# A change to a kernel

A Trainium2 kernel in raw Bass. Each change is traced through the code before it is run; then its result is given, and at the end why.

## The inputs

From the reference program:

~~~python
kernel_name = 'mk_adaln_d1_jaxref_r4_4acef3'
_drawn_inputs = setup_inputs
def setup_inputs(seed: int=0):
    np.random.seed(seed)
    _w = jnp.asarray
    def _L0_attn_setup():
        import jax, jax.numpy as jnp
        import numpy as np
        import math
        D_MODEL = 512
        NUM_HEADS = 16
        HEAD_DIM = D_MODEL // NUM_HEADS
        key = jax.random.key(seed)
        k_x, k_wqkv, k_bqkv, k_wo, k_bo = jax.random.split(key, 5)
        B, S = (2, 512)
        scale = 1.0 / math.sqrt(D_MODEL)
        return {'x': jax.random.normal(k_x, (B, S, D_MODEL), dtype=jnp.float32), 'w_qkv': jax.random.normal(k_wqkv, (3 * D_MODEL, D_MODEL), dtype=jnp.float32) * scale, 'b_qkv': jax.random.normal(k_bqkv, (3 * D_MODEL,), dtype=jnp.float32) * 0.01, 'w_out': jax.random.normal(k_wo, (D_MODEL, D_MODEL), dtype=jnp.float32) * scale, 'b_out': jax.random.normal(k_bo, (D_MODEL,), dtype=jnp.float32) * 0.01}
    _L0_attn_in = _L0_attn_setup()
    def _L0_ffn_setup():
        import jax, jax.numpy as jnp
        import numpy as np
        H = 512
        F = 352
        E = 64
        TOP_K = 6
        CAP = 128
        SCALE = 1.0
        F_SH = 2 * F
        B, S = (1, 512)
        key = jax.random.key(seed)
        ks = jax.random.split(key, 8)
        s = 0.02
        return {'hidden_states': jax.random.normal(ks[0], (B, S, H), jnp.float32), 'gate_w': jax.random.normal(ks[1], (E, H), jnp.float32) * s, 'w_gate': jax.random.normal(ks[2], (E, H, F), jnp.float32) * s, 'w_up': jax.random.normal(ks[3], (E, H, F), jnp.float32) * s, 'w_down': jax.random.normal(ks[4], (E, F, H), jnp.float32) * s, 'sh_gate': jax.random.normal(ks[5], (F_SH, H), jnp.float32) * s, 'sh_up': jax.random.normal(ks[6], (F_SH, H), jnp.float32) * s, 'sh_down': jax.random.normal(ks[7], (H, F_SH), jnp.float32) * s}
    _L0_ffn_in = _L0_ffn_setup()
    _L0_c = _w((lambda *s: np.random.randn(*s).astype(np.float32) * 0.05)(2, 512))
    _L0_wmod = _w((lambda *s: np.random.randn(*s).astype(np.float32) * 0.05)(512, 6 * 512) * 512 ** (-0.5))
    _d = {'L0_attn_x': _L0_attn_in['x'], 'L0_attn_w_qkv': _L0_attn_in['w_qkv'], 'L0_attn_b_qkv': _L0_attn_in['b_qkv'], 'L0_attn_w_out': _L0_attn_in['w_out'], 'L0_attn_b_out': _L0_attn_in['b_out'], 'L0_ffn_gate_w': _L0_ffn_in['gate_w'], 'L0_ffn_w_gate': _L0_ffn_in['w_gate'], 'L0_ffn_w_up': _L0_ffn_in['w_up'], 'L0_ffn_w_down': _L0_ffn_in['w_down'], 'L0_ffn_sh_gate': _L0_ffn_in['sh_gate'], 'L0_ffn_sh_up': _L0_ffn_in['sh_up'], 'L0_ffn_sh_down': _L0_ffn_in['sh_down'], 'L0_c': _L0_c, 'L0_wmod': _L0_wmod}
    _x0 = _d['L0_attn_x']
    _d['L0_attn_x'] = jax.random.normal(jax.random.fold_in(jax.random.key(seed), 1), (2, 1024, 512), dtype=_x0.dtype)
    del _x0
    return _d
def setup_inputs(seed=0):
    import zlib
    import numpy as np
    out = dict(_drawn_inputs(seed))
    spreads = {}
    factors = {'L0_attn_b_qkv': 8.0,
     'L0_attn_b_out': 8.0,
     'L0_ffn_gate_w': 8.0,
     'L0_ffn_w_gate': 8.0,
     'L0_ffn_w_up': 8.0,
     'L0_ffn_w_down': 8.0,
     'L0_ffn_sh_gate': 4.014,
     'L0_ffn_sh_up': 3.924,
     'L0_ffn_sh_down': 3.919}
    for name, (base, spread) in spreads.items():
        noise = np.random.default_rng([zlib.crc32(name.encode()), seed]).standard_normal(out[name].shape)
        drawn = base * np.exp(spread * noise) if base else spread * noise
        out[name] = jnp.asarray(drawn.astype(out[name].dtype))
    for name, factor in factors.items():
        out[name] = (out[name] * factor).astype(out[name].dtype)
    return out
~~~

## The kernel

This version passes the check below. Parts that the changes do not touch are left out, as marked.

~~~python
from contextlib import ExitStack
import concourse.bass as bass
from concourse import mybir
P = 128
F32 = mybir.dt.float32
F32R = mybir.dt.float32r
BF16 = mybir.dt.bfloat16
U32 = mybir.dt.uint32
ACT = mybir.ActivationFunctionType
ALU = mybir.AluOpType
AX_X = mybir.AxisListType.X
B, S, D = 2, 1024, 512
T = B * S
KD = D // P
NT = T // P
TB = S // P
H, HD = 16, 32
HG = P // HD
NG = H // HG
GT = 4
GN = GT * P
NGRP = T // GN
HB = S // GN
E, F, TOPK, CAP = 64, 352, 6, 128
FC = -(-F // P)
FR = F - (FC - 1) * P
HALVES = 2
TD = T + P
EPS = 1e-5
SCALE = float(HD) ** -0.5
MASKED = 1e30
DROPPED = float(1 << 20)
SA, CA, GA, SB, CB, GB = range(6)
START, DSTART = 1, 16
UNROLL = 4
class Arena:
    def __init__(self, tensor, words):
        self.tensor, self.words, self.used = tensor, words, 0
    def carve(self, shape, dt=F32):
# ... lines 40 to 46 left out
        assert self.used <= self.words, (self.used, self.words)
        if dt is not F32:
            v = v.bitcast(dt)
        if len(shape) == 3:
# ... lines 51 to 54 left out
def build(nc, x, wqkv, bqkv, wo, bo, gatew, wgu, wd, shgu, shd, c, wmod, out):
    x_rows = x.rearrange("(t p) d -> p t d", p=P)
    out_rows = out.rearrange("(t p) d -> p t d", p=P)
    h2_dram = nc.dram_tensor("h2_dram", [TD, D], F32, kind="Internal").ap()
    ga_dram = nc.dram_tensor("ga_dram", [P, D], F32, kind="Internal").ap()
    oT_dram = nc.dram_tensor("oT_dram", [D, T], F32, kind="Internal").ap()
    slot_dram = nc.dram_tensor("slot_dram", [CAP * E, 2], F32, kind="Internal").ap()
    h2_rows = h2_dram.rearrange("(t p) d -> p t d", p=P)
    half_rows = out.rearrange("(n p) d -> p n d", p=P // B)
    oT_cols = oT_dram.rearrange("(k p) t -> p k t", p=P)
    with ExitStack() as ctx:
        def sb(name, shape, dt=F32, scope=ctx):
            return scope.enter_context(nc.sbuf_tensor(name, shape, dt))
        def sem(name):
            return ctx.enter_context(nc.semaphore(name))
        def wait_alone(eng, what, value):
            eng.wait_ge(what, value)
            eng.nop(nofuse=True)
        psum = ctx.enter_context(nc.psum_tensor("psum", [P, 8, 512], F32))
        ident = sb("ident", [P, P])
# ... lines 75 to 81 left out
        rowsB = sb("rowsB", [P, 3, B, D])
        bq = sb("bq", [P, 3, NG])
        iota_e = sb("iota_e", [P, E])
        tile_tok = sb("tile_tok", [P, NT])
        dest_u = [sb(f"dest_u{u}", [P, GT, TOPK], U32) for u in range(2)]
        entry = [sb(f"entry{u}", [P, GT, TOPK, 2]) for u in range(2)]
        HOME = -(-nc.sbuf_base // 64) * 64
        def at(offset, name, shape, dt=F32):
            return nc.alloc_sbuf_tensor_at(name, shape, dt, offset=HOME + offset)
        KB = 1024
# ... lines 92 to 102 left out
        HALF = P // B
# ... lines 104 to 136 left out
        MODS = (SA, CA, GA, CB, SB, GB)
        COLS = (SA, CA, GA)
        ROWS = (CB, SB, GB)
        FIXES = {}
        for m in MODS:
            FIXES[m] = max(FIXES.values(), default=0) + {CA: 1, CB: 1, GA: 4, GB: 4}.get(m, 0)
        H_BANKS = 4
        V_BANKS = (4, 5)
        TURN_BANK = 7
# ... lines 146 to 149 left out
        N_BASED = T // HALF
        N_ROWS = len(ROWS) * B * B
# ... lines 152 to 167 left out
        rden_T = carve([P, 2, P])
        bqs = carve([P, NG])
        oS = carve([P, B, S])
        bqs_ready = sem("bqs_ready")
# ... lines 172 to 179 left out
        SP_HEADS, POOL_HEADS = range(HG // 2 + 1), range(HG // 2 + 1, HG)
# ... lines 181 to 186 left out
        rb_copied = sem("rb_copied")
        o_done = sem("o_done")
        o_stored = [sem("o_stored0"), sem("o_stored1")]
        BANKS = (4, 5)
        O_BANK = 6
        P_BANK = 7
        units = [(i, h) for i in range(TB) for h in range(HG)]
        NU = len(units)
        uses, of_unit = [], []
        for n, (i, h) in enumerate(units):
            of_unit.append([])
            for j0 in range(0, i + 1, 4):
                of_unit[-1].append(len(uses))
                uses.append((i, h, j0))
        assert len(uses) % 2 == 0
        PER = len(uses) // 2
        PROJ = [("q", 0), ("q", 1), ("k", 0), ("k", 1), ("v", 0), ("v", 1), ("vt", 0), ("vt", 1)]
        NP = len(PROJ)
        SPLITS = 4
        PIECES = {0: (0, 2), 1: (4, 6), 2: (8, 10), 3: (12, 14), 4: (16, 20), 5: (22, 26), 6: (28,), 7: (30,)}
        at_unit = {n: (p, piece) for p, ns in PIECES.items() for piece, n in enumerate(ns)}
        ends = {ns[-1]: p for p, ns in PIECES.items()}
        DMAS = 2 * 16
        def use_no(it, m):
            return it * PER + m // 2
        def p_bank(r, p):
            return O_BANK if isinstance(r, int) and r == 0 and p % 2 else P_BANK
        def emptied(r, p):
            return r * (NP // 2) + p // 2 + 1
        def s_bank(n):
            return psum[:, 2 * (n % 2):2 * (n % 2) + 2, :].rearrange("p a b -> p (a b)")
        def pairs(step):
            def run(eng):
                with eng.Fori(0, NG - 1) as g:
                    for b in range(B):
                        step(g, b, False)
                for b in range(B):
                    step(NG - 1, b, b == B - 1)
            return run
        def successor(g, b):
            return (g, 1) if b == 0 else (g + 1, 0)
        def empty_proj(eng, mine, r, p, g, b):
            if p % 2 != mine:
                return
            eng.wait_ge(p_ready, r * NP + p + 1)
            kind, n = PROJ[p]
            src = psum[:, p_bank(r, p), :]
            half = slice(n * GN, (n + 1) * GN)
            def project(dst, part, scale, bias):
                bias = bias[:, g:g + 1] if isinstance(g, int) else bias[:, bass.ds(g, 1)]
                if mine == 0:
                    return nc.scalar.activation(dst, src, ACT.Identity, bias=bias, scale=scale)
                return nc.vector.tensor_scalar(dst, src, scale, bias, ALU.mult, ALU.add)
            if kind in ("q", "k"):
                part = "qk".index(kind)
                args = (part, (-SCALE, 1.0)[part], (bqs, bq[:, 1, :])[part])
                project(part_lo[part][:, half], *args).then_inc(p_free[mine], 1)
            elif kind == "v":
                project(vT[:, half], 2, 1.0, bq[:, 2, :]).then_inc(p_free[mine], 1)
            else:
                dst = v[b][:, n * 4:n * 4 + 4, :].rearrange("p a b -> p (a b)")
                ins = nc.scalar.copy(dst, src) if mine == 0 else nc.vector.tensor_copy(dst, src)
                ins.then_inc(p_free[mine], 1)
        def empty_unit(eng, mine, it, m):
            i, h, j0 = uses[m]
            if m % 2 != mine:
                return
            eng.wait_ge(t_ready[mine], use_no(it, m) + 1)
            w = (min(i + 1, j0 + 4) - j0) * P
            if i >= 2:
                eng.wait_ge(pv_done, it * TB + i - 1)
            dst = pT[:, i % 2, h, j0 * P:j0 * P + w]
            src = psum[:, BANKS[mine], 0:w]
            ins = nc.scalar.copy(dst, src) if mine == 0 else nc.vector.tensor_copy(dst, src)
            ins.then_inc(t_free[mine], 1)
        def split(eng, vector, done, r, p):
            part, n = "qk".index(PROJ[p][0]), PROJ[p][1]
            half = slice(n * GN, (n + 1) * GN)
            wait_alone(eng, p_free[p % 2], emptied(r, p))
            vector.tensor_copy(part_hi[part][:, half].bitcast(F32R), part_lo[part][:, half]).then_inc(done[0], 1)
            wait_alone(eng, done[0], first_or(r, p) + 1)
            vector.tensor_tensor(part_lo[part][:, half], part_lo[part][:, half], part_hi[part][:, half],
                                 ALU.subtract).then_inc(done[1], 1)
        def first_or(r, p):
            return p if isinstance(r, int) and r == 0 else (r - 1) * SPLITS + p
        def lay_parts(eng, done, splits, b, laid, heads=range(HG)):
            for part, buf, which in ((0, qs[b], (0, 0, 1, 1)), (1, ks[b], (0, 1, 0, 1))):
                eng.wait_ge(done, splits + 2 * (part + 1))
                for h in heads:
                    for row, lo in enumerate(which):
                        src = (part_lo if lo else part_hi)[part]
                        eng.dma_start(buf[row * HD:(row + 1) * HD, h, :].bitcast(F32),
                                      src[h * HD:(h + 1) * HD, :]).then_inc(laid, 16)
        NW = KD * 2 * F
        WORDS = NW + FC * D
        HOT_W = GT * TOPK * E
        WB = 3
        XB = 6
        AB = 4
        NI = E + NT
        FIRST, LAST = 8, 2
        BETWEEN = NT - FIRST - LAST
        order = [("shared", t) for t in range(FIRST)]
        for e in range(E):
            order.append(("routed", e))
            if (e + 1) * BETWEEN // E > e * BETWEEN // E and e + 1 < E:
                order.append(("shared", FIRST + e * BETWEEN // E))
        order += [("shared", t) for t in range(len(order) - E, NT)]
        assert sorted(n for kind, n in order if kind == "shared") == list(range(NT)) and len(order) == NI
        def item(m):
            return order[m]
# ... lines 298 to 305 left out
        def shared_before(m):
            return sum(item(i)[0] == "shared" for i in range(m))
# ... lines 308 to 310 left out
        sh_raw = [at((128 + 34 * q) * KB, f"sh_raw{q}", [P, WORDS]) for q in range(HALVES)]
        xe = [at(int(o * KB), f"xe{u}", [P, D]) for u, o in enumerate((187.25, 92, 179, 181, 183, 185))]
        slots = at(189 * KB + 256, "slots", [P, E, 2])
        slot_tok = at(189 * KB + 768, "slot_tok", [P, E], U32)
        def gu_of(buf):
            return buf[:, 0:NW].rearrange("p (k f) -> p k f", k=KD)
        def wd_of(buf):
            return buf[:, NW:WORDS].rearrange("p (k d) -> p k d", k=FC)
        PIECES_OF_W = ((P, slice(0, NW)), (P, slice(NW, NW + (FC - 1) * D)), (FR, slice(NW + (FC - 1) * D, WORDS)))
# ... lines 320 to 350 left out
        BESIDE = {}
# ... lines 352 to 357 left out
        def four(kind, it):
            return [(kind, it, n) for n in range(4)]
        AFTER = [("pos", 0, 0), ("lg", 1, 0), *four("op", 2), ("op", 3, 0), ("op", 3, 1), ("pos", 1, 0), ("op", 3, 2),
                 ("op", 3, 3)]
        AFTER_BANKS = (5, 4, 7, 0, 1, 2, 3, 5, 6, 7, 0)
        WITH_PASS = {0: [*four("th", 2), ("lg", 2, 0)], 2: [("pos", 2, 0)], 4: [*four("th", 3), ("lg", 3, 0)],
                     6: [("pos", 3, 0)]}
        WITH_BANKS = (5, 7, 4)
        SCATTER_AT = {0: 1, 1: 2, 3: 3}
        ROUTED_AT = 5
# ... lines 368 to 375 left out
        ALL_P = 2 * NG * NP
        ALL_U = 2 * NG * NU
        LAST_IT = 2 * NG - 1
# ... lines 379 to 410 left out
        placed = [sem("placed0"), sem("placed1")]
        def wait_for(eng, what, value):
            if value > 0:
                eng.wait_ge(what, value)
        def load_gu(eng, buf, gu_rows, done):
            eng.dma_start(gu_of(buf), gu_rows.rearrange("p (k f) -> p k f", k=KD)).then_inc(done, 16)
        def load_wd(eng, buf, wd_rows, done):
            eng.dma_start(wd_of(buf)[:, 0:FC - 1, :],
                          wd_rows[0:(FC - 1) * P, :].rearrange("(k p) d -> p k d", p=P)).then_inc(done, 16)
            eng.dma_start(wd_of(buf)[0:FR, FC - 1, :], wd_rows[(FC - 1) * P:F, :]).then_inc(done, 16)
        def gather(pool, m):
            if m >= NI:
# ... lines 423 to 430 left out
            pool.indirect_dma_start(
                out=xe[m % XB][:, :], out_offset=None, in_=h2_dram,
                in_offset=bass.IndirectOffsetOnAxis(ap=slot_tok[:, n:n + 1], axis=0),
                bounds_check=TD - 1, oob_is_err=True).then_inc(xe_in[m % XB], 16)
        words4 = AB * D + 4 * F
# ... lines 436 to 465 left out
        PRODUCTS = ((0, 0), (0, 1), (1, 0))
        FULL_AND_REST = ((P, slice(0, FC - 1)), (FR, slice(FC - 1, FC)))
        SHARED_D = 6
        def hidden_T(rows, ks):
            return psum[0:rows, 1, ks.start * P:ks.stop * P].rearrange("p (k c) -> p k c", c=P)
        def next_item(n):
            if n < 0:
                return 0
            return passes[n][0] + 1 if last_unit[passes[n][0]] == n and passes[n][0] + 1 < NI else None
        def d_bank(m):
            kind, e = item(m)
            return SHARED_D if kind == "shared" else 4 + e % 2
        def last_in_bank(m):
            same = [i for i in range(m) if d_bank(i) == d_bank(m)]
            return same[-1] if same else None
        with nc.Block() as block:
            @block.sync
            def _(sp):
                sp.dma_start(cT, c).then_inc(c_in, 16)
                def load_mod(n):
                    sp.dma_start(wm[n][:, :, :], wmod[MODS[n]]).then_inc(wm_in[n], 16)
                def load_rows(g):
                    sp.dma_start(xs1[g // HB][:, g % HB * GT:(g % HB + 1) * GT, :],
                                 x_rows[:, g * GT:(g + 1) * GT, :]).then_inc(x_in[g], 16)
# ... lines 490 to 513 left out
                def load_w(g):
                    sp.dma_start(wg[:, :, :], wqkv[g].rearrange("p (a c) -> p a c", c=P)).then_inc(wg_in, 16)
                def load_oT(it):
                    sp.dma_start(oT[it % 2][:, :, :], oT_cols[:, 0:KD - 1, it * GN:(it + 1) * GN])\
                        .then_inc(oT_in[it % 2], 16)
                def load_x(it):
                    sp.dma_start(xs[it % 2][:, :, :], out_rows[:, it * GT:(it + 1) * GT, :])\
                        .then_inc(x3_in[it % 2], 16)
                def store_x1(it):
                    sp.wait_ge(x1_done, it * GT + GT)
                    sp.dma_start(out_rows[:, it * GT:(it + 1) * GT, :], xs[it % 2][:, :, :]).then_inc(out_base[it], 16)
                def store_h2(it):
                    sp.wait_ge(h2_ready, it * GT + GT)
                    sp.dma_start(h2_rows[:, it * GT:(it + 1) * GT, :], h2[:, :, :]).then_inc(h2_out[it], 16)
                def beside_last():
                    sp.wait_ge(p_ready, ALL_P)
                    def load_wo(b):
                        sp.dma_start(woG[b][:, :, :], wo).then_inc(wo_in[b], 16)
                        for part in range(B):
                            sp.dma_start(gaB[part * HALF:(part + 1) * HALF, b, :],
                                         ga_dram[b * HALF:(b + 1) * HALF, :]).then_inc(wo_in[b], 16)
                    load_wo(0)
                    load_oT(0)
                    sp.wait_ge(based, 16 * N_BASED)
                    sp.wait_ge(s_ready, LAST_IT * NU)
                    load_x(0)
                    load_oT(1)
                    load_x(1)
                    load_wo(1)
                    sp.dma_start(gw[:, :, :], gatew).then_inc(w3_in, 16)
                    sp.wait_ge(y_mm, GT)
                    load_oT(2)
                    store_x1(0)
                    sp.wait_ge(y_mm, 2 * GT)
                    load_oT(3)
                    store_h2(0)
                    sp.wait_ge(out_base[0], 16)
                    load_x(2)
                    store_x1(1)
                    store_h2(1)
                    sp.wait_ge(out_base[1], 16)
                    load_x(3)
                def step(g, b, last):
                    it = g * B + b
                    if not last:
                        lay_parts(sp, split_next[1], it * SPLITS, successor(g, b)[1],
                                  parts_in[successor(g, b)[1]])
                    if b == 0 and not isinstance(g, int):
                        sp.wait_ge(p_ready, (it + 1) * NP + 6)
                        load_w(g + 1)
                    if last:
                        beside_last()
                    sp.wait_ge(o_done, START + it * TB + TB)
                    if isinstance(g, int):
                        return
                    sp.dma_start(oT_cols[:, bass.ds(g, 1), b * S:(b + 1) * S].rearrange("p a t -> p (a t)"),
                                 oS[:, b, :]).then_inc(o_stored[b], 16)
                for b in range(B):
                    sp.sem_inc(o_stored[b], DSTART)
                lay_parts(sp, split_first[1], 0, 0, parts_first[0], SP_HEADS)
                keep_mod_rows()
                for b in range(B):
                    sp.dma_start(out[b * S:(b + 1) * S, :], x[b * S:(b + 1) * S, :]).then_inc(x_copied, 16)
                sp.wait_ge(const_v, 5)
                sp.wait_ge(const_g, 7)
                sp.dma_start(slot_dram.rearrange("(p e) w -> p e w", e=E), empty[:, :, :]).then_inc(init_out, 16)
                pairs(step)(sp)
                for b in range(B):
                    sp.wait_ge(o_stored[b], DSTART + 16 * (NG - 1))
                sp.wait_ge(init_out, 16)
                for q in range(HALVES):
                    load_gu(sp, sh_raw[q], shgu[q], sh_in)
                    load_wd(sp, sh_raw[q], shd[q], sh_in)
                    sp.wait_ge(sh_in, 48 * (q + 1))
                load_gu(sp, wbuf[0], wgu[0], gu_in[0])
                load_wd(sp, wbuf[0], wd[0], wd_in[0])
                store_x1(2)
                store_x1(3)
                store_h2(2)
                store_h2(3)
                sp.wait_ge(dest_ready, NGRP)
                sp.wait_ge(lg_mm, NGRP)
                for it in range(NGRP):
                    sp.wait_ge(h2_out[it], 16)
                    sp.wait_ge(out_base[it], 16)
                for e in range(1, E):
                    if e == WB:
                        for u in range(2):
                            sp.wait_ge(placed[u], NGRP // 2 * GT * TOPK * 16)
                        sp.dma_start(slots[:, :, :], slot_dram.rearrange("(p e) w -> p e w", e=E))\
                            .then_inc(slots_in, 16)
                    if e >= WB:
                        sp.wait_ge(u_mm, last_unit[routed_item[e - WB]] + 1)
                    load_gu(sp, wbuf[e % WB], wgu[e], gu_in[e % WB])
                    if e < WB:
                        load_wd(sp, wbuf[e % WB], wd[e], wd_in[e % WB])
            @block.gpsimd
            def _(pool):
                nc.gpsimd.iota(iota_e[:, :], [[1, E]], base=0, channel_multiplier=0,
                               allow_small_or_imprecise_dtypes=True).then_inc(const_g, 1)
                nc.gpsimd.iota(tile_tok[:, :], [[P, NT]], base=0, channel_multiplier=1,
                               allow_small_or_imprecise_dtypes=True).then_inc(const_g, 1)
                nc.gpsimd.iota(empty[:, :, 0], [[0, E]], base=T, channel_multiplier=1,
                               allow_small_or_imprecise_dtypes=True).then_inc(const_g, 1)
                pool.wait_ge(const_v, 5)
                nc.gpsimd.affine_select(out=ident[:, :], in_=ident[:, :], compare_op=ALU.not_equal, fill=1.0,
                                        base=0, pattern=[[-1, P]], channel_multiplier=1).then_inc(const_g, 1)
                nc.gpsimd.affine_select(out=ident_bf[:, :], in_=ident_bf[:, :], compare_op=ALU.not_equal,
                                        fill=1.0, base=0, pattern=[[-1, P]], channel_multiplier=1)\
                    .then_inc(const_g, 1)
                nc.gpsimd.affine_select(out=mask_bf[:, :], in_=mask_bf[:, :], compare_op=ALU.is_ge, fill=MASKED,
                                        base=0, pattern=[[-1, P]], channel_multiplier=1).then_inc(const_g, 1)
                nc.gpsimd.affine_select(out=before_bf[:, :], in_=ones_bf[:, :], compare_op=ALU.is_gt, fill=0.0,
                                        base=0, pattern=[[1, P]], channel_multiplier=-1).then_inc(const_g, 1)
                pool.dma_start(h2_rows[:, NT, :], zeros[:, :]).then_inc(scattered, 16)
                pool.wait_ge(scattered, 16)
                def step(g, b, last):
                    for p in range(SPLITS):
                        if not last:
                            split(pool, nc.gpsimd, split_next, g * B + b + 1, p)
                    if isinstance(g, int) and not last:
                        pool.wait_ge(boga_ready, 1)
                        pool.wait_ge(x_copied, 16 * B)
                        for n in range(N_BASED):
                            rows = slice(n * HALF // S * HALF, (n * HALF // S + 1) * HALF)
                            pool.dma_start(half_rows[:, n, :], boga[rows, :], accum_op=ALU.add).then_inc(based, 16)
                lay_parts(pool, split_first[1], 0, 0, parts_first[1], POOL_HEADS)
                pairs(step)(pool)
                def scatter(it):
                    wait_alone(pool, dest_ready, it + 1)
                    for t in range(GT):
                        for k in range(TOPK):
                            pool.indirect_dma_start(
                                out=slot_dram, out_offset=bass.IndirectOffsetOnAxis(ap=dest_u[it % 2][:, t, k:k + 1], axis=0),
                                in_=entry[it % 2][:, t, k, :], in_offset=None, bounds_check=CAP * E - 1,
                                oob_is_err=False).then_inc(placed[it % 2], 16)
                pool.wait_ge(h2_out[0], 16)
                pool.wait_ge(h2_out[1], 16)
                pool.wait_ge(o_done, START + (LAST_IT + 1) * TB)
                pool.wait_ge(based, 16 * N_BASED)
                for m in range(2):
                    gather(pool, m)
                scatter(0)
                pool.wait_ge(y_mm, NGRP * GT)
                for m in range(2, XB):
                    gather(pool, m)
                settled = 0
                for m in range(NI):
                    if m in SCATTER_AT:
                        scatter(SCATTER_AT[m])
                    if m < FIRST - XB:
                        pool.wait_ge(h2_out[(m + XB) // GT], 16)
                        gather(pool, m + XB)
                    elif m == ROUTED_AT:
# ... lines 668 to 675 left out
                    if kind == "shared":
                        pool.wait_ge(out_base[t // GT], 16)
                    if m and "routed" in (kind, item(m - 1)[0]):
                        for i in range(settled, m):
                            wait_alone(pool, added[i % AB], (i // AB + 1) * 16)
# ... lines 681 to 683 left out
                    else:
                        pool.indirect_dma_start(
                            out=out, out_offset=bass.IndirectOffsetOnAxis(ap=slot_tok[:, t:t + 1], axis=0),
                            in_=dsc[m % AB], in_offset=None, compute_op=ALU.add,
                            bounds_check=T - 1, oob_is_err=False).then_inc(added[m % AB], 16)
                for i in range(NI - AB, NI):
                    pool.wait_ge(added[i % AB], (i // AB + 1) * 16)
            @block.tensor
            def _(pe):
                def vector(n):
                    pe.wait_ge(wm_in[n], 16)
                    if n >= 2:
                        pe.wait_ge(mod_out, n - 1)
                    for k in range(KD):
                        last = nc.tensor.matmul(psum[:, V_BANKS[n % 2], :], cs_wide[:, k, :], wm[n][:, k, :],
                                                start=(k == 0), stop=(k == KD - 1))
                    last.then_inc(mod_mm, 1)
                def turn_vector(n):
                    m = MODS[n]
                    pe.wait_ge(mod_out, n + 1)
                    if FIXES[m]:
                        pe.wait_ge(mod_fix, FIXES[m])
                    if n:
                        pe.wait_ge(modT_out, n)
                    for k in range(KD):
                        last = nc.tensor.transpose(psum[:, TURN_BANK, k * P:(k + 1) * P], mod_row[:, m, k * P:(k + 1) * P],
                                                   ident[:, :])
                    last.then_inc(modT_mm, 1)
                def turn_x(g):
                    pe.wait_ge(xn_ready, (g + 1) * GT)
                    for k in range(KD):
                        q = g * KD + k
                        if q >= H_BANKS:
                            pe.wait_ge(h_out, q - H_BANKS + 1)
                        for t in range(GT):
                            last = nc.tensor.transpose(psum[:, q % H_BANKS, t * P:(t + 1) * P],
                                                       xs1[g // HB][:, g % HB * GT + t, k * P:(k + 1) * P], ident[:, :])
                        last.then_inc(h_mm, 1)
                def project(r, p, g, b, n_w, piece=None):
                    kind, n = PROJ[p]
                    if piece is None or piece == 0:
                        if p == 0:
                            pe.wait_ge(wg_in, n_w * 16)
                        if isinstance(r, int) and r == 0:
                            if p >= 2:
                                pe.wait_ge(p_free[p % 2], emptied(r, p - 2))
# ... lines 730 to 739 left out
                    else:
                        part = "qkv".index(kind)
                        if isinstance(r, int) and r == 0:
                            pe.wait_ge(h_out, (n + 1) * KD)
                        for k in range(KD) if piece is None else range(piece * KD // 2, (piece + 1) * KD // 2):
# ... lines 745 to 750 left out
                def scores(it, b, n):
                    i, h = units[n]
                    if n >= 2:
                        pe.wait_ge(probs, it * NU + n - 1)
                    s = s_bank(n)
                    w = (i + 1) * P
                    for a in range(0, w, 512):
                        e = min(w, a + 512)
                        nc.tensor.matmul(s[:, a:e], qs[b][:, h, i * P:(i + 1) * P], ks[b][:, h, a:e],
                                         start=True, stop=(e < w))
                    nc.tensor.matmul(s[:, i * P:w], ident_bf[:, :], mask_bf[:, :], start=False, stop=True)\
                        .then_inc(s_ready, 1)
                def turn(it, n):
                    i, h = units[n]
                    pe.wait_ge(probs, it * NU + n + 1)
                    for m in of_unit[n]:
                        j0 = uses[m][2]
                        pe.wait_ge(t_free[m % 2], START + use_no(it, m))
                        for j in range(j0, min(i + 1, j0 + 4)):
                            last = nc.tensor.transpose(psum[:, BANKS[m % 2], (j - j0) * P:(j - j0 + 1) * P],
                                                       prob[:, n % 4, j * P:(j + 1) * P], ident[:, :])
                        last.then_inc(t_ready[m % 2], 1)
                def values(it, b, i, thirds=range(3)):
# ... lines 774 to 778 left out
                    for j in [j for q in thirds for j in range(q * (i + 1) // 3, (q + 1) * (i + 1) // 3)]:
                        for h in range(HG):
                            last = nc.tensor.matmul(psum[h * HD:(h + 1) * HD, O_BANK, 0:P],
                                                    v[b][:, j, h * HD:(h + 1) * HD], pT[:, i % 2, h, j * P:(j + 1) * P],
                                                    start=(j == 0), stop=(j == i))
                    if 2 not in thirds:
                        return
                    last.then_inc(pv_done, 1)
# ... lines 787 to 792 left out
                def wait_emptied(key):
                    kind, it, n = key
                    if kind == "op":
                        pe.wait_ge(x1_done, it * GT + n + 1)
                    elif kind == "th":
                        pe.wait_ge(h2t_out, it * KD + n + 1)
                    elif kind == "lg":
                        pe.wait_ge(r_sub, it + 1)
                    else:
                        pe.wait_ge(pos_read, it + 1)
                def piece(key):
                    kind, it, n = key
                    bank = bank_of[key]
                    if one_before[key] is not None:
                        wait_emptied(one_before[key])
                    elif bank < 4:
# ... lines 809 to 817 left out
                    if kind == "op":
                        b = it // HB
                        if n == 0:
                            pe.wait_ge(bg_ready, b + 1)
                            pe.wait_ge(oT_in[it % 2], (it // 2 + 1) * 16)
                            pe.wait_ge(o_done, START + (NG * B - B + b + 1) * TB)
                        first = it % HB * GN + n * P
                        for k in range(KD):
# ... lines 826 to 843 left out
                    else:
                        pe.wait_ge(pick_ready, it + 1)
                        for t in range(GT):
                            out_t = psum[:, bank, t * E:(t + 1) * E]
                            nc.tensor.matmul(out_t, before_bf[:, :], picked[:, t, :], start=True, stop=False)
                            for u in range(t):
                                nc.tensor.matmul(out_t, ones_bf[:, :], picked[:, u, :], start=False, stop=False)
                            last = nc.tensor.matmul(out_t, ones_bf[:, :], carry_bf[:, :], start=False, stop=True)
                        last.then_inc(pos_mm, 1)
                def step(g, b, last):
                    it = g * B + b
                    g2, b2 = successor(g, b)
                    for n in range(NU):
                        if n + 2 < NU:
                            scores(it, b, n + 2)
                        turn(it, n)
                        if not last and n in at_unit:
                            p, part = at_unit[n]
                            project(it + 1, p, g2, b2, g2 + 1, part)
                        if last and n in BESIDE:
                            piece(BESIDE[n])
                        if n >= HG and n % HG:
                            values(it, b, n // HG - 1, [n % HG - 1])
                    if not last:
                        pe.wait_ge(parts_in[b2], (g + 1) * DMAS * 16)
                        scores(it + 1, b2, 0)
                        scores(it + 1, b2, 1)
                    values(it, b, TB - 1)
# ... lines 872 to 894 left out
                scores(0, 0, 1)
                pairs(step)(pe)
                for key in AFTER:
                    piece(key)
                def turn_rows(m):
                    if m is None:
                        return
                    pe.wait_ge(xe_in[m % XB], (m // XB + 1) * 16)
                    wait_for(pe, xt_out, m)
                    wait_for(pe, xt_lo, shared_before(m))
                    for k in range(KD):
                        last = nc.tensor.transpose(psum[:, 0, k * P:(k + 1) * P], xe[m % XB][:, k * P:(k + 1) * P],
                                                   ident[:, :])
                    last.then_inc(xt_mm, 1)
                def half(n, up):
# ... lines 910 to 912 left out
                    for k in range(KD):
# ... lines 914 to 918 left out
                        for x, w in PRODUCTS:
                            last = nc.tensor.matmul(psum[:, 2 + up, 0:F], xeT_parts[x][:, k, :],
                                                    gu_of(sh_parts[q][w])[:, k, cols],
                                                    start=(k == 0 and (x, w) == PRODUCTS[0]),
                                                    stop=(k == KD - 1 and (x, w) == PRODUCTS[-1]))
                    last.then_inc(u_mm if up else g_mm, 1)
                def turn_hidden(n):
                    if n < 0:
                        return
                    pe.wait_ge(gu_out, n + 1)
                    wait_for(pe, gt_out, n)
                    for k in range(FC):
                        w = P if k < FC - 1 else FR
                        last = nc.tensor.transpose(psum[0:w, 1, k * P:(k + 1) * P], gu[n % 2][:, k * P:k * P + w],
                                                   ident[:, :])
                    last.then_inc(gt_mm, 1)
                def down(n):
# ... lines 936 to 943 left out
                    else:
                        parts = [wd_of(w) for w in sh_parts[q]]
                    if q == 0 and last_in_bank(m) is not None:
                        pe.wait_ge(d_read, last_in_bank(m) + 1)
                    final = HALVES - 1 if kind == "shared" else 0
                    for k in range(FC):
                        w = P if k < FC - 1 else FR
                        for x, y in PRODUCTS:
                            last = nc.tensor.matmul(psum[:, d_bank(m), :], guT_parts[n % 2][x][0:w, k, :],
                                                    parts[y][0:w, k, :],
                                                    start=(q == 0 and k == 0 and (x, y) == PRODUCTS[0]),
                                                    stop=(q == final and k == FC - 1 and (x, y) == PRODUCTS[-1]))
                    last.then_inc(d_mm, 1)
                pe.wait_ge(x1_done, NGRP * GT)
# ... lines 958 to 978 left out
            def _(act):
# ... lines 980 to 982 left out
                def keep_vector(n):
                    act.wait_ge(mod_mm, n + 1)
                    nc.scalar.copy(mod_row[:, MODS[n], :], psum[:, V_BANKS[n % 2], :]).then_inc(mod_out, 1)
                def deviation_of(g):
                    act.wait_ge(ln_var, g + 1)
                    nc.scalar.activation(std[:, g * GT:(g + 1) * GT], var[:, g * GT:(g + 1) * GT], ACT.Sqrt)\
                        .then_inc(ln_std, 1)
                def modulate(g):
                    b = g // HB
                    act.wait_ge(modT_out, 2)
                    for k in range(KD):
                        q = g * KD + k
                        act.wait_ge(h_mm, q + 1)
                        nc.scalar.activation(hT[:, k, g * GN:(g + 1) * GN], psum[:, q % H_BANKS, :],
                                             ACT.Identity, bias=modT[:, 0, k, b:b + 1],
                                             scale=modT[:, 1, k, b:b + 1]).then_inc(h_out, 1)
                def exps(it, n):
                    i, h = units[n]
                    w = (i + 1) * P
                    act.wait_ge(low_ready, it * NU + n + 1)
                    if h == 0 and not (isinstance(it, int) and i < 2):
                        act.wait_ge(rden_ready, START + it * TB + i - 1)
                    nc.scalar.activation(prob[:, n % 4, 0:w], s_bank(n)[:, 0:w], ACT.Exp,
                                         bias=low[:, i % 2, h:h + 1], scale=-1.0,
                                         accum_out=den[:, i % 2, h:h + 1]).then_inc(probs, 1)
                def round_shared(q):
                    act.wait_ge(sh_in, 48 * (q + 1))
                    for rows, cols in PIECES_OF_W:
                        nc.scalar.copy(sh_parts[q][0][0:rows, cols], sh_raw[q][0:rows, cols]).then_inc(sh_hi, 1)
                def keep_h(it, k):
                    if it:
                        act.wait_ge(lg_mm, it)
                    act.wait_ge(h2t_mm, it * KD + k + 1)
                    nc.scalar.copy(h2T[:, k, :], psum[:, bank_of["th", it, k], :]).then_inc(h2t_out, 1)
                def deviation(it):
                    act.wait_ge(l2_var, it + 1)
                    nc.scalar.activation(std3[it % 2], var3[it % 2], ACT.Sqrt).then_inc(l2_std, 1)
                def exp_logits(it):
                    act.wait_ge(r_sub, it + 1)
                    nc.scalar.activation(lexp[:, :, :], lsub[:, :, :], ACT.Exp).then_inc(r_exp, 1)
                def beside(n):
                    kind, it, j = BESIDE.get(n - 1, (None, 0, 0))
                    if kind == "th":
                        keep_h(it, j)
                    if n == 15:
                        deviation(0)
                    elif n == 19:
                        deviation(1)
                    elif n == 26:
                        exp_logits(0)
                def stage_after():
                    keep_h(1, KD - 1)
                    exp_logits(1)
                    round_shared(0)
                    deviation(2)
                    round_shared(1)
                def after_pass(n):
                    if n == 0:
                        for k in range(KD):
                            keep_h(2, k)
                    elif n == 1:
                        deviation(3)
                        exp_logits(2)
                    elif n == 4:
                        for k in range(KD):
                            keep_h(3, k)
                    elif n == 5:
                        exp_logits(3)
                def step(g, b, last):
                    it = g * B + b
                    g2, b2 = successor(g, b)
                    for n in range(NU):
                        if last:
                            beside(n)
                        for m in of_unit[n]:
                            empty_unit(act, 0, it, m)
                        if n + 2 < NU:
                            if n >= 2:
                                m = of_unit[n - 2][-1]
                                act.wait_ge(t_ready[m % 2], use_no(it, m) + 1)
                            exps(it, n + 2)
                        if not last and n in ends:
                            empty_proj(act, 0, it + 1, ends[n], g2, b2)
                    if not last:
                        exps(it + 1, 0)
                        exps(it + 1, 1)
# ... lines 1069 to 1087 left out
                exps(0, 1)
                pairs(step)(act)
                stage_after()
                def keep_rows(m):
# ... lines 1092 to 1103 left out
                def round_hidden(n):
                    if n < 0:
                        return
                    act.wait_ge(gt_mm, n + 1)
                    wait_for(act, d_mm, n - 1)
                    for rows, ks in FULL_AND_REST:
                        i_ = nc.scalar.copy(guT_parts[n % 2][0][0:rows, ks, :], hidden_T(rows, ks))
                    i_.then_inc(gt_hi, 1)
# ... lines 1112 to 1132 left out
            def _(dve):
# ... lines 1134 to 1148 left out
                def moments(g):
                    tiles = range(g * GT, (g + 1) * GT)
                    row = slice(g * GT, (g + 1) * GT)
                    dve.wait_ge(x_in[g], 16)
                    for t in tiles:
                        nc.vector.bn_stats(stats[:, t, :], xs1[g // HB][:, t % TB, :]).then_inc(ln_v, 1)
                    dve.wait_ge(ln_v, g * N1 + GT)
                    for t in tiles:
                        nc.vector.bn_aggr(mv[:, t, :], stats[:, t, :]).then_inc(ln_v, 1)
                    dve.wait_ge(ln_v, g * N1 + 2 * GT)
                    nc.vector.tensor_scalar(var[:, row], mv[:, row, 1], EPS, None, ALU.add).then_inc(ln_var, 1)
                def standardize(g):
                    row = slice(g * GT, (g + 1) * GT)
                    dve.wait_ge(ln_std, g + 1)
                    nc.vector.reciprocal(rstd[:, row], std[:, row]).then_inc(ln_v, 1)
                    dve.wait_ge(ln_v, g * N1 + N1)
                    for t in range(g * GT, (g + 1) * GT):
                        x_t = xs1[g // HB][:, t % TB, :]
                        nc.vector.tensor_scalar(x_t, x_t, mv[:, t, 0:1], rstd[:, t:t + 1],
                                                ALU.subtract, ALU.mult).then_inc(xn_ready, 1)
# ... lines 1169 to 1183 left out
                def keep_turned(n):
                    dve.wait_ge(modT_mm, n + 1)
                    nc.vector.tensor_copy(modT[:, (SA, CA).index(MODS[n]), :, :],
                                          psum[:, TURN_BANK, :].rearrange("p (k b x) -> p k b x", b=B, x=HALF)[:, :, :, 0])\
                        .then_inc(modT_out, 1)
                def lows(it, n):
                    i, h = units[n]
                    dve.wait_ge(s_ready, it * NU + n + 1)
                    nc.vector.tensor_reduce(low[:, i % 2, h:h + 1], s_bank(n)[:, 0:(i + 1) * P], AX_X, ALU.min)\
                        .then_inc(low_ready, 1)
                def combine(it, i, b, g):
                    dve.wait_ge(rb_done, it * TB + i + 1)
                    if i == 0:
                        dve.wait_ge(o_stored[b], DSTART + g * 16)
                    nc.vector.tensor_copy(rden_T[:, i % 2, :], psum[:, O_BANK, P:2 * P])\
                        .then_inc(rb_copied, 1)
                    dve.wait_ge(rb_copied, it * TB + i + 1)
                    nc.vector.tensor_tensor(oS[:, b, i * P:(i + 1) * P], psum[:, O_BANK, 0:P],
                                            rden_T[:, i % 2, :], ALU.mult).then_inc(o_done, 1)
                done = [0]
                def then(ins):
                    done[0] += 1
                    ins.then_inc(r_v, 1)
                    wait_alone(dve, r_v, done[0])
                def rest_of_shared(q):
                    for n, (rows, cols) in enumerate(PIECES_OF_W):
                        dve.wait_ge(sh_hi, q * len(PIECES_OF_W) + n + 1)
                        nc.vector.tensor_tensor(sh_parts[q][1][0:rows, cols], sh_raw[q][0:rows, cols],
                                                sh_parts[q][0][0:rows, cols].bitcast(F32), ALU.subtract)\
                            .then_inc(sh_lo, 1)
                l2 = [0]
                def moment(ins):
                    l2[0] += 1
                    ins.then_inc(l2_v, 1)
# ... lines 1218 to 1316 left out
                def scale_wo(b):
                    dve.wait_ge(wo_in[b], 16 * (1 + B))
                    nc.vector.tensor_tensor(woG[b][:, :, :], woG[b][:, :, :],
                                            gaB[:, b:b + 1, :].broadcast_to([P, KD, D]), ALU.mult).then_inc(bg_ready, 1)
# ... lines 1321 to 1372 left out
                def in_pass(n):
# ... lines 1374 to 1386 left out
                    elif n == 7:
                        place(3)
                def step(g, b, last):
                    it = g * B + b
                    g2, b2 = successor(g, b)
                    for n in range(NU):
                        if last:
                            beside(n)
                        if n + 2 < NU:
                            lows(it, n + 2)
                        for m in of_unit[n]:
                            empty_unit(dve, 1, it, m)
                        if not last and n in ends:
                            empty_proj(dve, 1, it + 1, ends[n], g2, b2)
                        if n % HG == HG - 1:
                            i = n // HG
                            dve.wait_ge(probs, it * NU + n + 1)
                            nc.vector.reciprocal(rden[:, i % 2, :], den[:, i % 2, :]).then_inc(rden_ready, 1)
                        if n % HG == 0 and n > HG:
                            combine(it, n // HG - 2, b, g)
                    combine(it, TB - 2, b, g)
                    if not last:
                        lows(it + 1, 0)
                        lows(it + 1, 1)
                    combine(it, TB - 1, b, g)
# ... lines 1412 to 1441 left out
                def rest_of_rows(m):
                    if m is None or item(m)[0] == "routed":
                        return
                    dve.wait_ge(xt_out, m + 1)
                    if shared_before(m):
                        dve.wait_ge(u_mm, last_unit[shared_item[shared_before(m) - 1]] + 1)
                    nc.vector.tensor_tensor(xeT_parts[1][:, :, :].rearrange("p k c -> p (k c)"), psum[:, 0, :],
                                            xeT_parts[0][:, :, :].rearrange("p k c -> p (k c)").bitcast(F32),
                                            ALU.subtract).then_inc(xt_lo, 1)
                def rest_of_hidden(n):
                    if n < 0:
                        return
                    dve.wait_ge(gt_hi, n + 1)
                    wait_for(dve, d_mm, n - 1)
                    for rows, ks in FULL_AND_REST:
                        i_ = nc.vector.tensor_tensor(guT_parts[n % 2][1][0:rows, ks, :], hidden_T(rows, ks),
                                                     guT_parts[n % 2][0][0:rows, ks, :].bitcast(F32), ALU.subtract)
                    i_.then_inc(gt_out, 1)
# ... lines 1460 to 1482 left out
                def take_slots():
                    dve.wait_ge(slots_in, 16)
                    nc.vector.tensor_copy(slot_tok[:, :], slots[:, :, 0]).then_inc(tok_ready, 1)
                    nc.vector.tensor_scalar(w_row[:, 1, :], slots[:, :, 0], float(S), None, ALU.is_ge)\
                        .then_inc(weights_v, 1)
                    dve.wait_ge(weights_v, 1)
                    nc.vector.tensor_tensor(w_row[:, 1, :], w_row[:, 1, :], slots[:, :, 1], ALU.mult)\
                        .then_inc(weights_v, 1)
                    dve.wait_ge(weights_v, 2)
                    nc.vector.tensor_tensor(w_row[:, 0, :], slots[:, :, 1], w_row[:, 1, :], ALU.subtract)\
                        .then_inc(weights_v, 1)
                    dve.wait_ge(weights_v, 3)
# ... lines 1495 to 1518 left out
def lay_out(a):
    import numpy as np
    E_ = {}
# ... lines 1522 to 1539 left out
def kernel(**inputs):
    import numpy as _np
    import concourse.bacc as _bacc
    from concourse.bass_utils import run_bass_kernel_spmd as _run
    arrays = lay_out({k: _np.asarray(v) for k, v in inputs.items()})
    nc = _bacc.Bacc("TRN2", target_bir_lowering=False, num_devices=1)
    args = {k: nc.dram_tensor(k, v.shape, mybir.dt.from_np(v.dtype), kind="ExternalInput").ap()
            for k, v in arrays.items()}
    o = nc.dram_tensor("out", [T, D], F32, kind="ExternalOutput").ap()
    build(nc, out=o, **args)
    r = _run(nc, [arrays], core_ids=[0])
    return r.results[0]["out"].reshape(B, S, D)
~~~

## The check

Each version is built for the chip and then run in the instruction-level simulator with its race detector on. The run must end, and the outputs must be finite and agree with the reference within bounds. A version can fail by a data race, a semaphore race, a deadlock, NaN or inf, wrong values, a read of memory that it has not written, or a refusal by the build. The simulator fills memory that was never written with NaN and refuses most reads of bytes that still belong to an earlier tile.

## Change 1, to the kernel above

~~~diff
--- before.py
+++ after.py
@@ -217,11 +217,9 @@
             return psum[:, 2 * (n % 2):2 * (n % 2) + 2, :].rearrange("p a b -> p (a b)")
         def pairs(step):
             def run(eng):
-                with eng.Fori(0, NG - 1) as g:
+                for g in range(NG):
                     for b in range(B):
-                        step(g, b, False)
-                for b in range(B):
-                    step(NG - 1, b, b == B - 1)
+                        step(g, b, g == NG - 1 and b == B - 1)
             return run
         def successor(g, b):
             return (g, 1) if b == 0 else (g + 1, 0)
~~~

### Trace

1. One hunk, in `pairs`.
   - The runtime loop `with eng.Fori(0, NG - 1) as g:` plus the peeled pair for `NG - 1` becomes `for g in range(NG):`.
   - It runs on all five engines. The `last` argument is `g == NG - 1 and b == B - 1`.
   - `NG = H // HG` is 4 and `B` is 2, so `it` still runs 0..7.
   - No buffer, bank or count is edited. The type of `g` changes from a loop register to a Python int for g = 0, 1, 2, and so does the type of `it`.

2. Trip counts. Before: 3 x 2 trips plus (3,0) and (3,1). After: (0,0) to (3,1), with `last` true only at (3,1). The sequence of pairs is identical. Is any step sensitive to the type of `g`? Several lines test `isinstance(..., int)`, so each is taken in turn.

3. `empty_proj`: `bias[:, g:g + 1] if isinstance(g, int) else bias[:, bass.ds(g, 1)]`. Both forms name column g, for g up to 3 of `bq` [P, 3, NG] and `bqs` [P, NG]. This closes.

4. `p_bank`, `first_or` and the printed part of `project` test `isinstance(r, int) and r == 0`. Inside a step r is `it + 1`, so 1 to 7 and never 0. `first_or(1, 0)` is 0 and `first_or(2, 0)` is 4, the same arithmetic as before. This closes.

5. `exps`: `if h == 0 and not (isinstance(it, int) and i < 2)` guards the wait on `rden_ready`. For every `it` the wait at i = 0 and i = 1 now disappears. Can Exp overwrite `den[:, 0, :]` before the previous pass's reciprocal has read it?
   - Take `exps(1, 0)`. It waits `low_ready` at NU + 1 = 33, raised by `lows(it + 1, 0)`.
   - VectorE issues that after its n = 31 reciprocal. The Trainium skill on PSUM calls the VectorE queue strict FIFO, and its VectorE page says the next op does not start until the pipe empties, although an op that is not held may start earlier.
   - Between that reciprocal and `lows(1, 0)`, `combine(it, TB - 2, b, g)` waits on `rb_copied`, raised by VectorE's own later copy. The reciprocal's last write lies well before it.
   - The i = 1 case has still more VectorE work in between. No failure here.

6. Sync engine, `step`: `if b == 0 and not isinstance(g, int):` guards `sp.wait_ge(p_ready, (it + 1) * NP + 6)` and `load_w(g + 1)`. Formerly g = 0, 1, 2 loaded weight groups 1, 2, 3 and raised `wg_in` by 16 each. Now g is always an int, so none of the three loads is emitted. Does anything else load `wg`? `load_w` is a local function of the sync block. A first load must lie in left-out sync lines, because group 0 is needed before the loop. The passing counts confirm it: `wg` is one buffer, group 0 gives 16, and `n_w = g2 + 1` needs 16 for group 0, 32 for group 1.

7. TensorE against that count.
   - it = 0: `successor(0, 0)` is (0, 1), so `project(1, 0, 0, 1, 1, 0)` waits `wg_in` >= 16, which is met.
   - it = 1: `successor(0, 1)` is (1, 0). At n = 0, `at_unit[0]` is (0, 0), so `project(2, 0, 1, 0, 2, 0)` executes `pe.wait_ge(wg_in, n_w * 16)`, that is 32.
   - The increment that raised it to 32 was the removed load. TensorE stops here and never resumes.

8. Sync engine, later in the same step: `if isinstance(g, int): return` now also skips every store of `oS` to `oT_cols`. `o_stored[b]` stays at `DSTART` = 16. VectorE's `combine` at i = 0, g = 1 waits for `DSTART + 16` = 32, and the final sync wait wants 16 + 48. This is a second independent stop, reached later, at it = 2.

9. GpSimd: `if isinstance(g, int) and not last:` now emits the 32 accumulating DMAs into `out` at seven steps instead of one. The Trainium skill on DMA says that accumulates on the same bytes need a semaphore wait between them, and none waits on `based` in between. Is a second batch ever issued?
   - At it = 0 the first batch follows the waits on `boga_ready` and on `x_copied` at 32.
   - At it = 1, `split(..., 2, 0)` comes first and waits `p_free[0]` >= `emptied(2, 0)` = 2 * 4 + 0 + 1 = 9.
   - r = 0 and r = 1 supply four each, 8 in all. The ninth needs the projection on which TensorE is stopped.
   - So the second batch stays behind the hang, and the overlapping accumulates do not run. Where `boga_ready` is raised is left out; a later raise would only delay the first batch.

10. Could the others rescue TensorE? Sync at it = 1 sits in `lay_parts` on `split_next[1]`, which needs the same splits. ScalarE and VectorE wait for `t_ready`, `s_ready` or `p_ready` from TensorE. Nothing raises `wg_in`.

11. Weighing: the missing weight load stops TensorE at it = 1 on every schedule. The missing `oS` stores and the repeated accumulates lie behind it. The forecast is a deadlock.

Verdict before the run: it deadlocks (chance of passing: 2 in 100).

### Result

The version deadlocked.

~~~text
DeadlockException: Deadlock detected!
simulate(): machine quiescent with 20 timeline(s) still parked — deadlock:
  core 0 I-11662: parked on SemWait { wait: SyncWait { sync_type: semaphore, id: 152, ant_name: Some("low_ready"), wait_mode: sem_ge_imm, wait_value: Some(36), wait_reg: None }, receive_overhead_ns: 8 }
  core 0 I-14622: parked on SemWait { wait: SyncWait { sync_type: semaphore, id: 151, ant_name: Some("s_ready"), wait_mode: sem_ge_imm, wait_value: Some(36), wait_reg: None }, receive_overhead_ns: 7 }
[cut]
~~~

## Trying a fix

Step 7 found this stop. TensorE raised `s_ready` to 35 before hanging on `wg_in`, so `lows(1, 3)` parks on `s_ready` 36 and `exps(1, 3)` on `low_ready` 36. Steps 6, 8 and 9 name the type tests that a repair must turn into tests of value.

~~~diff
--- before.py
+++ after.py
@@ -557,5 +557,5 @@
                         lay_parts(sp, split_next[1], it * SPLITS, successor(g, b)[1],
                                   parts_in[successor(g, b)[1]])
-                    if b == 0 and not isinstance(g, int):
+                    if b == 0 and g < NG - 1:
                         sp.wait_ge(p_ready, (it + 1) * NP + 6)
                         load_w(g + 1)
@@ -563,7 +563,7 @@
                         beside_last()
                     sp.wait_ge(o_done, START + it * TB + TB)
-                    if isinstance(g, int):
+                    if g == NG - 1:
                         return
-                    sp.dma_start(oT_cols[:, bass.ds(g, 1), b * S:(b + 1) * S].rearrange("p a t -> p (a t)"),
+                    sp.dma_start(oT_cols[:, g:g + 1, b * S:(b + 1) * S].rearrange("p a t -> p (a t)"),
                                  oS[:, b, :]).then_inc(o_stored[b], 16)
                 for b in range(B):
@@ -630,5 +630,5 @@
                         if not last:
                             split(pool, nc.gpsimd, split_next, g * B + b + 1, p)
-                    if isinstance(g, int) and not last:
+                    if g == NG - 1 and not last:
                         pool.wait_ge(boga_ready, 1)
                         pool.wait_ge(x_copied, 16 * B)
@@ -999,5 +999,5 @@
                     w = (i + 1) * P
                     act.wait_ge(low_ready, it * NU + n + 1)
-                    if h == 0 and not (isinstance(it, int) and i < 2):
+                    if h == 0 and not (it == 0 and i < 2):
                         act.wait_ge(rden_ready, START + it * TB + i - 1)
                     nc.scalar.activation(prob[:, n % 4, 0:w], s_bank(n)[:, 0:w], ACT.Exp,
~~~

Three loads bring `wg_in` to 64, three stores per `b` bring `o_stored` to `DSTART` + 48, and `based` gets one batch of 32 additions. The `rden_ready` wait returns for later passes; for `it` 6 and 7 it is new at i < 2, but counts only reciprocals of the preceding pass, so it closes no cycle. The main risk is a left-out line that also tests the type of `g` or `it`; the unrolled code is also longer. A pass is likely. Chance of passing: 84 in 100.

The patched version passed the check.

The run confirms that the unrolled loop passes with value tests; it proves no hunk alone, and the patched version was not run on a chip. It cures the fault and keeps the unrolling. `wg_in` at 64 assumes group 0's left-out load. The forecast's "for `it` 6 and 7 it is new at i < 2" is false for `exps(6, 0)`, which `step` issued with a register `it`. The kernel passed without the new waits at `exps(6, 4)`, `exps(7, 0)` and `exps(7, 4)`.

## Why change 1 failed

The deciding rule comes from the code: a wait needs an increment that some engine issues. Before the change, the type test let the three loads through because `g` was a loop register for 0 to 2 and an int only in the peeled pair. A chip would hang too, since no instruction supplies the increment. The printed part of the message shows the waits on `s_ready` and `low_ready` that follow from this stop, not the wait on `wg_in` itself, which is read from the code.

The trace in hindsight. The forecast was right. Steps 6 and 7 decided it, resting on left-out lines for group 0's load; `n_w` = 2 and 32 recount correctly.

Step 10 is false in "ScalarE and VectorE wait for `t_ready`, `s_ready` or `p_ready` from TensorE". ScalarE's wait in `exps(1, 3)` is on `low_ready`, which VectorE raises; TensorE holds it only indirectly. Step 5 overstates the change in "For every `it` the wait at i = 0 and i = 1 now disappears": `exps(6, 4)`, `exps(7, 0)` and `exps(7, 4)` had an int `it` and no such wait before.

Step 8's missing stores are a second fault, and step 9's batch of 32 at seven steps is a third; the patched version has neither. Neither is needed for this hang: the wait that lacks the stores is at `it` = 2, and the second batch stands behind the stopped projection. Besides the ordering, seven batches would add `boga` seven times (not run). The patched version restores the `rden_ready` wait that step 5 found gone, so its pass does not test that step's claim that the wait can be spared in every pass.

To carry over. When a runtime loop is unrolled into Python, find every `isinstance(..., int)` test that stood for particular trips, first or last. Recount the loads, stores and increments it guards against the waits that need them, and check that work meant to run once still runs once.
